# Rebalancing of the attention pipeline across the scalar and vector engines: placement of the probability copies, and the order of work within each engine's step

A Trainium2 kernel in raw Bass, reviewed for correctness before it was run.

## The reference

~~~python
import numpy as np
import jax
import jax.numpy as jnp
def _softmax(x, axis=-1):
    return jax.nn.softmax(x, axis=axis)
def _gelu(x):
    return jax.nn.gelu(x, approximate=True)
def _silu(x):
    return jax.nn.silu(x)
def _sigmoid(x):
    return jax.nn.sigmoid(x)
def _layernorm(x, axis=-1, eps=1e-05):
    m = jnp.mean(x, axis=axis, keepdims=True)
    v = jnp.var(x, axis=axis, keepdims=True)
    return (x - m) / jnp.sqrt(v + eps)
def _scatter_add(tgt, idx, src, axis=0):
    return tgt.at[idx].add(src)
def _segment_sum(src, seg, n):
    return jax.ops.segment_sum(src, seg, n)
kernel_name = 'mk_macaron_d2_jaxref_r8_1d0d26'
def setup_inputs(seed: int=0):
    np.random.seed(seed)
    _w = jnp.asarray
    def _L0_attn_setup():
        import jax, jax.numpy as jnp
        import numpy as np
        B, S, D = (4, 256, 128)
        key = jax.random.key(seed)
        k1, k2 = jax.random.split(key)
        x = jax.random.normal(k1, (B, S, D), dtype=jnp.float32)
        W = jax.random.normal(k2, (2 * D, D), dtype=jnp.float32) * 0.02
        return {'x': x, 'W': W}
    _L0_attn_in = _L0_attn_setup()
    def _L0_ffn_setup():
        import jax, jax.numpy as jnp
        import numpy as np
        BLOCK_SIZE = 32
        FP6_E2M3_MAX = 7.5
        def _build_fp6_e2m3_grid():
            vals = set()
            for bits in range(64):
                s = bits >> 5 & 1
                e = bits >> 3 & 3
                m = bits & 7
                v = m / 8.0 if e == 0 else (1.0 + m / 8.0) * 2.0 ** (e - 1)
                vals.add(-v if s else v)
            return np.array(sorted(vals), dtype=np.float32)
        _GRID = jnp.asarray(_build_fp6_e2m3_grid())
        def _nearest_on_grid(x, grid):
            idx = jnp.clip(jnp.searchsorted(grid, x), 0, grid.shape[0] - 1)
            idx_lo = jnp.maximum(idx - 1, 0)
            v_hi = grid[idx]
            v_lo = grid[idx_lo]
            return jnp.where(jnp.abs(x - v_lo) <= jnp.abs(x - v_hi), v_lo, v_hi)
        def _mx_quantize(t, eps=1e-30):
            rows, K = t.shape
            blocks = t.reshape(rows, K // BLOCK_SIZE, BLOCK_SIZE)
            scales = jnp.maximum(jnp.max(jnp.abs(blocks), axis=-1) / FP6_E2M3_MAX, eps)
            q = _nearest_on_grid(blocks / scales[..., None], _GRID)
            return (q, scales)
        key = jax.random.key(seed)
        k1, k2, k3 = jax.random.split(key, 3)
        x = jax.random.normal(k1, (8, 1024, 128), dtype=jnp.float32)
        weight = jax.random.normal(k2, (128, 128), dtype=jnp.float32) * 0.02
        bias = jax.random.normal(k3, (128,), dtype=jnp.float32) * 0.02
        return {'x': x, 'weight': weight, 'bias': bias}
    _L0_ffn_in = _L0_ffn_setup()
    def _L1_attn_setup():
        import jax, jax.numpy as jnp
        import numpy as np
        from jax import lax
        D_MODEL = 128
        D_INNER = 2 * D_MODEL
        D_STATE = 16
        D_CONV = 4
        DT_RANK = 64
        DT_MIN = 0.001
        DT_MAX = 0.1
        BATCH = 4
        SEQ = 256
        key = jax.random.key(seed)
        ks = jax.random.split(key, 8)
        s = lambda fan_in: 1.0 / np.sqrt(fan_in)
        x = jax.random.normal(ks[0], (BATCH, SEQ, D_MODEL), dtype=jnp.float32)
        W_in = jax.random.uniform(ks[1], (D_MODEL, 2 * D_INNER), jnp.float32, -s(D_MODEL), s(D_MODEL))
        conv_w = jax.random.uniform(ks[2], (D_INNER, 1, D_CONV), jnp.float32, -s(D_CONV), s(D_CONV))
        conv_b = jax.random.uniform(ks[3], (D_INNER,), jnp.float32, -s(D_CONV), s(D_CONV))
        W_x = jax.random.uniform(ks[4], (D_INNER, DT_RANK + 2 * D_STATE), jnp.float32, -s(D_INNER), s(D_INNER))
        W_dt = jax.random.uniform(ks[5], (DT_RANK, D_INNER), jnp.float32, -s(DT_RANK), s(DT_RANK))
        b_dt = jax.random.uniform(ks[6], (D_INNER,), jnp.float32, -s(DT_RANK), s(DT_RANK))
        A_log = jnp.log(jnp.broadcast_to(jnp.arange(1, D_STATE + 1, dtype=jnp.float32), (D_INNER, D_STATE)))
        D_param = jnp.ones((D_INNER,), dtype=jnp.float32)
        W_out = jax.random.uniform(ks[7], (D_INNER, D_MODEL), jnp.float32, -s(D_INNER), s(D_INNER))
        return {'x': x, 'W_in': W_in, 'conv_w': conv_w, 'conv_b': conv_b, 'W_x': W_x, 'W_dt': W_dt, 'b_dt': b_dt, 'A_log': A_log, 'D_param': D_param, 'W_out': W_out}
    _L1_attn_in = _L1_attn_setup()
    def _L1_ffn_setup():
        import jax, jax.numpy as jnp
        import numpy as np
        B, T, DIM = (2, 256, 128)
        H, DH, E, K = (16, 64, 8, 2)
        key = jax.random.key(seed)
        ks = jax.random.split(key, 7)
        s = 0.02
        return {'x': jax.random.normal(ks[0], (B, T, DIM), jnp.float32), 'Wq': jax.random.normal(ks[1], (H, DH, DIM), jnp.float32) * s, 'Wk': jax.random.normal(ks[2], (H, DH, DIM), jnp.float32) * s, 'Wv': jax.random.normal(ks[3], (E, DH, DIM), jnp.float32) * s, 'Ws': jax.random.normal(ks[4], (H, E, DIM), jnp.float32) * s, 'Wd': jax.random.normal(ks[5], (H, E, DIM), jnp.float32) * s, 'Wo': jax.random.normal(ks[6], (E, DIM, DH), jnp.float32) * s}
    _L1_ffn_in = _L1_ffn_setup()
    _d = {'L0_attn_x': _L0_attn_in['x'], 'L0_attn_W': _L0_attn_in['W'], 'L0_ffn_weight': _L0_ffn_in['weight'], 'L0_ffn_bias': _L0_ffn_in['bias'], 'L1_attn_W_in': _L1_attn_in['W_in'], 'L1_attn_conv_w': _L1_attn_in['conv_w'], 'L1_attn_conv_b': _L1_attn_in['conv_b'], 'L1_attn_W_x': _L1_attn_in['W_x'], 'L1_attn_W_dt': _L1_attn_in['W_dt'], 'L1_attn_b_dt': _L1_attn_in['b_dt'], 'L1_attn_A_log': _L1_attn_in['A_log'], 'L1_attn_D_param': _L1_attn_in['D_param'], 'L1_attn_W_out': _L1_attn_in['W_out'], 'L1_ffn_Wq': _L1_ffn_in['Wq'], 'L1_ffn_Wk': _L1_ffn_in['Wk'], 'L1_ffn_Wv': _L1_ffn_in['Wv'], 'L1_ffn_Ws': _L1_ffn_in['Ws'], 'L1_ffn_Wd': _L1_ffn_in['Wd'], 'L1_ffn_Wo': _L1_ffn_in['Wo']}
    _x0 = _d['L0_attn_x']
    _d['L0_attn_x'] = jax.random.normal(jax.random.fold_in(jax.random.key(seed), 1), (8, 512, 128), dtype=_x0.dtype)
    del _x0
    return _d
def reference(L0_attn_x, L0_attn_W, L0_ffn_weight, L0_ffn_bias, L1_attn_W_in, L1_attn_conv_w, L1_attn_conv_b, L1_attn_W_x, L1_attn_W_dt, L1_attn_b_dt, L1_attn_A_log, L1_attn_D_param, L1_attn_W_out, L1_ffn_Wq, L1_ffn_Wk, L1_ffn_Wv, L1_ffn_Ws, L1_ffn_Wd, L1_ffn_Wo):
    def _L0_attn_ref(x, W):
        import jax, jax.numpy as jnp
        import numpy as np
        B, S, D = (4, 256, 128)
        d = x.shape[-1]
        kv = x @ W.T
        K, V = (kv[..., :d], kv[..., d:])
        n = x.shape[-2]
        causal = jnp.tril(jnp.ones((n, n), dtype=bool))
        mask = jnp.where(causal, jnp.float32(0.0), -jnp.inf).astype(x.dtype)
        scores = jnp.einsum('bqd,bkd->bqk', x, K) + mask
        attn = jax.nn.softmax(scores, axis=-1)
        return x + jnp.einsum('bqk,bkd->bqd', attn, V)
    def _L0_ffn_ref(x, weight, bias):
        import jax, jax.numpy as jnp
        import numpy as np
        BLOCK_SIZE = 32
        FP6_E2M3_MAX = 7.5
        def _build_fp6_e2m3_grid():
            vals = set()
            for bits in range(64):
                s = bits >> 5 & 1
                e = bits >> 3 & 3
                m = bits & 7
                v = m / 8.0 if e == 0 else (1.0 + m / 8.0) * 2.0 ** (e - 1)
                vals.add(-v if s else v)
            return np.array(sorted(vals), dtype=np.float32)
        _GRID = jnp.asarray(_build_fp6_e2m3_grid())
        def _nearest_on_grid(x, grid):
            idx = jnp.clip(jnp.searchsorted(grid, x), 0, grid.shape[0] - 1)
            idx_lo = jnp.maximum(idx - 1, 0)
            v_hi = grid[idx]
            v_lo = grid[idx_lo]
            return jnp.where(jnp.abs(x - v_lo) <= jnp.abs(x - v_hi), v_lo, v_hi)
        def _mx_quantize(t, eps=1e-30):
            rows, K = t.shape
            blocks = t.reshape(rows, K // BLOCK_SIZE, BLOCK_SIZE)
            scales = jnp.maximum(jnp.max(jnp.abs(blocks), axis=-1) / FP6_E2M3_MAX, eps)
            q = _nearest_on_grid(blocks / scales[..., None], _GRID)
            return (q, scales)
        batch_shape = x.shape[:-1]
        in_features = x.shape[-1]
        x2 = x.astype(jnp.float32).reshape(-1, in_features)
        w2 = weight.astype(jnp.float32)
        xq, xs = _mx_quantize(x2)
        wq, ws = _mx_quantize(w2)
        xd = (xq * xs[..., None]).reshape(x2.shape)
        wd = (wq * ws[..., None]).reshape(w2.shape)
        out = xd @ wd.T + bias
        return out.reshape(*batch_shape, -1)
    def _L1_attn_ref(x, W_in, conv_w, conv_b, W_x, W_dt, b_dt, A_log, D_param, W_out):
        import jax, jax.numpy as jnp
        import numpy as np
        from jax import lax
        D_MODEL = 128
        D_INNER = 2 * D_MODEL
        D_STATE = 16
        D_CONV = 4
        DT_RANK = 64
        DT_MIN = 0.001
        DT_MAX = 0.1
        BATCH = 4
        SEQ = 256
        xz = x @ W_in
        x_branch, z_branch = jnp.split(xz, 2, axis=-1)
        xc = jnp.pad(x_branch.transpose(0, 2, 1), ((0, 0), (0, 0), (D_CONV - 1, 0)))
        xc = lax.conv_general_dilated(xc, conv_w, (1,), 'VALID', dimension_numbers=('NCH', 'OIH', 'NCH'), feature_group_count=D_INNER)
        xc = xc + conv_b[None, :, None]
        x_conv = jax.nn.silu(xc.transpose(0, 2, 1))
        x_dbl = x_conv @ W_x
        dt_low = x_dbl[..., :DT_RANK]
        Bm = x_dbl[..., DT_RANK:DT_RANK + D_STATE]
        Cm = x_dbl[..., DT_RANK + D_STATE:]
        dt = jax.nn.sigmoid(dt_low @ W_dt + b_dt) * (DT_MAX - DT_MIN) + DT_MIN
        dt = jnp.maximum(dt, 0.0001)
        A = -jnp.exp(A_log)
        def step(h, inp):
            dt_t, B_t, C_t, x_t = inp
            dA = jnp.exp(dt_t[:, :, None] * A[None])
            h = dA * h + (dt_t * x_t)[:, :, None] * B_t[:, None, :]
            y_t = jnp.sum(h * C_t[:, None, :], axis=-1)
            return (h, y_t)
        h0 = jnp.zeros((x.shape[0], D_INNER, D_STATE), dtype=x.dtype)
        _, ys = lax.scan(step, h0, (dt.swapaxes(0, 1), Bm.swapaxes(0, 1), Cm.swapaxes(0, 1), x_conv.swapaxes(0, 1)))
        y = ys.swapaxes(0, 1)
        y = y + x_conv * D_param
        y = y * jax.nn.silu(z_branch)
        return y @ W_out
    def _L1_ffn_ref(x, Wq, Wk, Wv, Ws, Wd, Wo):
        import jax, jax.numpy as jnp
        import numpy as np
        B, T, DIM = (2, 256, 128)
        H, DH, E, K = (16, 64, 8, 2)
        scale = DH ** (-0.5)
        q = jnp.einsum('btc,hdc->bhtd', x, Wq)
        k = jnp.einsum('btc,hdc->bhtd', x, Wk)
        gate_v = jnp.einsum('btc,hec->bthe', x, Ws)
        w, sel = jax.lax.top_k(gate_v, K)
        wsig = jax.nn.sigmoid(w)
        oh = jax.nn.one_hot(sel, E, dtype=x.dtype)
        mix_v = jnp.einsum('bthk,bthke->bthe', wsig, oh)
        proj_v = jnp.einsum('btc,edc->bted', x, Wv)
        v = jnp.einsum('bthe,bted->bhtd', mix_v, proj_v)
        scores = jnp.einsum('bhid,bhjd->bhij', q * scale, k)
        probs = jax.nn.softmax(scores, axis=-1)
        attn = jnp.einsum('bhij,bhjd->bihd', probs, v)
        gate_o = jnp.einsum('btc,hec->bthe', x, Wd)
        _, sel_o = jax.lax.top_k(gate_o, K)
        mask_o = jax.nn.one_hot(sel_o, E, dtype=x.dtype).sum(axis=3)
        res = jnp.einsum('bthe,bthd,efd->bthf', mask_o, attn, Wo)
        return res.sum(axis=2)
    x = L0_attn_x
    x = x + 0.5 * _L0_ffn_ref(_layernorm(x, axis=-1), L0_ffn_weight, L0_ffn_bias)
    x = x + _L0_attn_ref(_layernorm(x, axis=-1), L0_attn_W)
    x = x + 0.5 * _L0_ffn_ref(_layernorm(x, axis=-1), L0_ffn_weight, L0_ffn_bias)
    x = x + 0.5 * _L1_ffn_ref(_layernorm(x, axis=-1), L1_ffn_Wq, L1_ffn_Wk, L1_ffn_Wv, L1_ffn_Ws, L1_ffn_Wd, L1_ffn_Wo)
    x = x + _L1_attn_ref(_layernorm(x, axis=-1), L1_attn_W_in, L1_attn_conv_w, L1_attn_conv_b, L1_attn_W_x, L1_attn_W_dt, L1_attn_b_dt, L1_attn_A_log, L1_attn_D_param, L1_attn_W_out)
    x = x + 0.5 * _L1_ffn_ref(_layernorm(x, axis=-1), L1_ffn_Wq, L1_ffn_Wk, L1_ffn_Wv, L1_ffn_Ws, L1_ffn_Wd, L1_ffn_Wo)
    return x
_drawn_inputs = setup_inputs
def setup_inputs(seed=0):
    import zlib
    import numpy as np
    out = dict(_drawn_inputs(seed))
    spreads = {'L1_attn_D_param': (1.0, 0.6)}
    factors = {'L0_ffn_bias': 3.847,
     'L1_attn_W_in': 2.726,
     'L1_attn_conv_w': 3.43,
     'L1_attn_conv_b': 4.406,
     'L1_attn_W_x': 8.0,
     'L1_attn_W_dt': 8.0,
     'L1_attn_b_dt': 23.723,
     'L1_attn_A_log': 8.0,
     'L1_attn_W_out': 2.701,
     'L1_ffn_Wq': 8.0,
     'L1_ffn_Wk': 8.0,
     'L1_ffn_Wv': 8.0,
     'L1_ffn_Ws': 8.0,
     'L1_ffn_Wd': 8.0,
     'L1_ffn_Wo': 8.0}
    for name, (base, spread) in spreads.items():
        noise = np.random.default_rng([zlib.crc32(name.encode()), seed]).standard_normal(out[name].shape)
        drawn = base * np.exp(spread * noise) if base else spread * noise
        out[name] = jnp.asarray(drawn.astype(out[name].dtype))
    for name, factor in factors.items():
        out[name] = (out[name] * factor).astype(out[name].dtype)
    return out
~~~

## The kernel before

This version passed the check below.

Parts that the change does not touch are left out, as marked.

~~~python
from contextlib import ExitStack
import concourse.bass as bass
from concourse import mybir
F32 = mybir.dt.float32
F32R = mybir.dt.float32r
U32 = mybir.dt.uint32
ALU = mybir.AluOpType
ACT = mybir.ActivationFunctionType
X = mybir.AxisListType.X
P = 128
LN_EPS = 1e-5
NEG = -3.0e38
QBLOCK = 32
FP6_MAX = 7.5
ROUND = 1.5 * 2.0 ** 20
DT_MIN, DT_MAX = 0.001, 0.1
def macaron_kernel(nc, x, L0_W, L0_w, L0_b, W_in, conv_w, conv_b, W_x, W_dt, b_dt, A_log, D_par,
                   W_out, Wq, Wk, Wv, Ws, Wd, Wo, out):
    B, S, D = x.shape
    J = S // P
    H, DH, _ = Wq.shape
    E = Wv.shape[0]
    DI = conv_w.shape[0]
    HALVES = DI // P
    NS = A_log.shape[1]
    RANK = W_dt.shape[0]
    XD = W_x.shape[1]
    CONV = conv_w.shape[2]
    NQ = D // QBLOCK
    JOBS = 2 * B + 3
    TV = P // E
    TO = P // H
    GV = S // TV
    GO = S // TO
    ctx = ExitStack()
    with ctx:
        def sb(name, shape, dt=F32, at=ctx):
            return at.enter_context(nc.sbuf_tensor(name, shape, dt))
        sems = {}
        def sem(name):
            if name not in sems:
                sems[name] = ctx.enter_context(nc.semaphore(name))
            return sems[name]
        ps = ctx.enter_context(nc.psum_tensor("ps", [P, 8, 512], F32))
        def zero_semaphores():
# ... lines 46 to 49 left out
        v_d = nc.dram_tensor("v_d", (JOBS, S, H * DH), F32).ap()
        x_in = nc.dram_tensor("x_in", (JOBS, S, D), F32).ap()
        x_res = nc.dram_tensor("x_res", (JOBS, S, D), F32).ap()
        pv_d = nc.dram_tensor("pv_d", (S, E * DH), F32).ap()
        mix_d = nc.dram_tensor("mix_d", (S, E * H), F32).ap()
        at_d = nc.dram_tensor("at_d", (JOBS, S, H * DH), F32).ap()
        mo_d = nc.dram_tensor("mo_d", (JOBS, S, H * E), F32).ap()
# ... lines 57 to 82 left out
        def links(eng, name):
            s, n = sem(name), [0]
            def link(ins):
                n[0] += 1
                ins.then_inc(s, 1)
                eng.wait_ge(s, n[0])
            return link
        def layer_norm(dve, link, xb, k, tag, bufs, part=None, done=None):
            stats, mv = bufs["stats"], bufs["mv"]
# ... lines 92 to 113 left out
        QUANT_PARTS = 15
        def quantise_part(dve, link, src, q, i, done):
# ... lines 116 to 118 left out
            def wide(a):
                return a.rearrange("p (n a) -> p n a", a=1).broadcast_to([P, n, QBLOCK])
            if i == 0:
                link(dve.tensor_reduce(sc, src, X, ALU.max, apply_absolute_value=True))
# ... lines 123 to 150 left out
        with ExitStack() as ph:
# ... lines 152 to 174 left out
            with nc.Block() as block:
# ... lines 176 to 215 left out
                def _(act):
# ... lines 217 to 223 left out
                    for h in range(H):
# ... lines 225 to 229 left out
                        if h >= 1:
                            act.wait_ge(sem("A_lo"), h)
                    for n, (_, dst) in enumerate(turns):
                        act.wait_ge(sem("turned"), n + 1)
                        act.activation(dst, ps[:, n % 2, 0:D], ACT.Copy).then_inc(sem("turn_out"), 1)
                    act.wait_ge(sem("blank"), 16 * (J * (H * (DH + E) + D) // S))
                @block.tensor
                def _(pe):
                    pe.wait_ge(sem("weights"), 16 * len(loads))
                    pe.wait_ge(sem("ident"), 1)
                    for h in range(H):
# ... lines 241 to 243 left out
                        pe.matmul(ps[:, 2 + h % 2, 0:D], w_raw["Wq"][o * DH:(o + 1) * DH, a, :],
                                  w_raw["Wk"][o * DH:(o + 1) * DH, a, :], start=True, stop=True).then_inc(sem("A_sum"), 1)
                    for n, (src, _) in enumerate(turns):
                        if n >= 2:
                            pe.wait_ge(sem("turn_out"), n - 1)
# ... lines 249 to 268 left out
        NCV, NCO = 8, 8
        VG, OG = GV // NCV, GO // NCO
        UNITS = H * J
        STEPS = UNITS + 6
        NB = 3
        QH = H // 4
        QW = QH * DH
        TOP_PARTS = 7
        UN = NS * HALVES
        NSC, NDC = 5, 3
        PIECES = {
            "post": [(4 + 2 * c, "omix", c) for c in range(NCO)] + [(21, "out", 0)],
            "prep": [(8, "norm", 0), (12, "gate", 0), (14, "gate", 1)] + [(22 + 2 * j, "value", j) for j in range(J)]
            + [(38 + 3 * c, "vmix", c) for c in range(NCV)],
            "front": [(19, "f_z", 0), (21, "f_lin", 0), (27, "f_norm", 0), (29, "f_key", 0), (30, "f_val", 0)]
            + [(32 + j, "f_score", j) for j in range(J)] + [((39, 40, 42, 43)[j], "f_turn", j) for j in range(J)]
            + [(45, "f_att", 0), (60, "f_z", 1), (62, "f_lin", 1)],
            "mamba": [(5, "m_norm", 0)] + [((6, 7, 9, 10)[c], "m_xz", c) for c in range(2 * HALVES)]
            + [(13, "m_dbl", 0)] + [(15 + 2 * c, "m_dt", c) for c in range(HALVES)] + [(UNITS, "m_out", 0)],
        }
        STEP_OF = {(what, c): step for pieces in PIECES.values() for step, what, c in pieces}
        NORM_AT, M_NORM_AT = 4, 1
        TOP_AT = (STEP_OF["gate", 1] + 2, 32)
        MIX_AT = TOP_AT[0] + 2 * TOP_PARTS
        CONV_AT, Z_AT, SILU_AT, DT_AT = 8, 13, 11, 19
        SCAN_AT = [22 + v * 38 // UN for v in range(UN)]
        PROJECT_AT = {h: J * h - 5 if h >= 2 else 0 for h in range(1, H + 1)}
        F_NORM_AT = (1, 24, 48)
        F_QUANT_AT = [[4 + i for i in range(QUANT_PARTS)], [51 + i // 2 for i in range(QUANT_PARTS)]]
        dbl_d = nc.dram_tensor("dbl_d", (2 * NS, S), F32).ap()
        with ExitStack() as ph:
            def t(name, shape, dt=F32):
                return sb("h_" + name, shape, dt, at=ph)
            x_prep = t("x_prep", [P, J, D])
            x_post = t("x_post", [P, J, D])
# ... lines 304 to 331 left out
            TB, VB, PB, EB = 2, 4, 5, 6
# ... lines 333 to 335 left out
                                    ("var_e", [P, J]), ("rstd", [P, J]), ("z", [P, J * NQ, QBLOCK]),
                                    ("p2", [P, J * NQ, QBLOCK]), ("mg", [P, J * NQ, QBLOCK]),
                                    ("t", [P, J * NQ, QBLOCK]), ("sc", [P, J * NQ]), ("rs", [P, J * NQ]),
                                    ("srcT", [P, S]), ("keyT", [P, S]), ("val", [P, J, D]), ("prob", [P, J, S]),
                                    ("probT", [P, J, S]), ("nmax", [P, J]), ("den", [P, J]), ("rden", [P, J])):
                    fb[name] = sb("f_" + name, shape, at=at)
            def mamba_buffers(at):
                for name, shape in (("x", [P, J, D]), ("nrm", [P, J, D]), ("nT", [P, S]), ("xpad", [P, HALVES, CONV - 1 + S]),
                                    ("zs", [P, HALVES, S]), ("conv", [P, HALVES, S]), ("th", [P, HALVES, S]),
                                    ("x_dbl", [XD, S]), ("decay", [P, NDC, S]), ("scan", [P, NSC, S]),
                                    ("b_rows", [P, 2, S]), ("c_rows", [P, 2, S]), ("y", [P, HALVES, S]),
                                    ("stats", [P, J, 6]), ("mv", [P, J, 2]), ("var_e", [P, J]), ("rstd", [P, J])):
                    mb[name] = sb("m_" + name, shape, at=at)
            def rows(a, s):
                return a[bass.ds(s, 1)].rearrange("a (j p) c -> p (a j) c", p=P)
            def turn(heads=None, prep=None, post=None, front=None, mamba=None, last=False):
                works = {"heads": heads, "prep": prep, "post": post, "front": front, "mamba": mamba}
                works = {name for name, s in works.items() if s is not None}
                projected = [h for h in range(1, H + 1) if ("prep" if h == H else "heads") in works]
                order = sorted(p for name in works & set(PIECES) for p in PIECES[name])
                assert all(a[0] < b[0] for a, b in zip(order, order[2:]))
                num = {(what, c): k + 1 for k, (_, what, c) in enumerate(order)}
                def by_act(v):
                    return "mamba" in works and (v % 2 == 1 or SCAN_AT[0] - 4 <= v < SCAN_AT[-1])
                def wait_probT(pe, v):
                    mine = [w for w in range(v + 1) if by_act(w) == by_act(v)]
                    pe.wait_ge(sem("probT_act" if by_act(v) else "probT_dve"), len(mine))
                def by_pool(v):
                    return v % 4 != 0
                def wait_drive(eng, v):
                    mine = [w for w in range(v + 1) if by_pool(w) == by_pool(v)]
                    eng.wait_ge(sem("drive_pool" if by_pool(v) else "drive_dve"), len(mine))
                def drive(eng, v):
                    n, h = divmod(v, HALVES)
                    if n == 0:
                        eng.wait_ge(sem("dtx"), 1)
                    eng.wait_ge(sem(f"b_in{n % 2}"), 16 * (n // 2 + 1))
                    if v >= NSC and v - NSC < HALVES:
                        eng.wait_ge(sem("read"), v - NSC + 1)
                    elif v >= NSC:
                        eng.wait_ge(sem("summed"), v - NSC - HALVES + 1)
                    eng.tensor_tensor(mb["scan"][:, v % NSC, :], mb["xpad"][:, h, CONV - 1:],
                                      mb["b_rows"][:, n % 2, :], ALU.mult).then_inc(sem("drive_pool" if by_pool(v) else "drive_dve"), 1)
                with nc.Block() as block:
                    @block.sync
                    def _(sp):
                        def v_load(q):
                            if q >= 2:
                                sp.wait_ge(sem("attended"), J * QH * (q - 1))
                            sp.dma_start(v_sb[:, q % 2, :, :], rows(v_d, heads)[:, :, q * QW:(q + 1) * QW]
                                         ).then_inc(sem(f"v_in{q}"), 16)
                        def att_store(q):
                            sp.wait_ge(sem("att"), QH * (q + 1))
                            sp.dma_start(rows(at_d, heads)[:, :, q * QW:(q + 1) * QW], att[:, q % 2, :, :]
                                         ).then_inc(sem(f"att_out{q % 2}"), 16)
                        def att2_load(c):
# ... lines 392 to 418 left out
                        def c_load(n):
                            if n >= 2:
                                sp.wait_ge(sem("read"), HALVES * (n - 1))
                            sp.dma_start(mb["c_rows"][:, n % 2, :], dbl_d[NS + n:NS + n + 1, :].broadcast_to([P, S])
                                         ).then_inc(sem(f"c_in{n % 2}"), 16)
                        if "prep" in works:
                            sp.dma_start(x_prep[:, :, :], rows(x_in, prep)).then_inc(sem("x_prep_in"), 16)
                        if "mamba" in works:
                            sp.dma_start(mb["x"][:, :, :], rows(x_res, mamba - B)).then_inc(sem("x_mamba_in"), 16)
                        if "front" in works:
                            sp.dma_start(fb["x"][:, :, :], rows(x, front - 1)).then_inc(sem("x_front_in"), 16)
                        for u in range(STEPS):
                            if "heads" in works:
                                for q in range(4):
                                    if u == (0, 0, J * QH + 4, 2 * J * QH + 4)[q]:
# ... lines 434 to 436 left out
                            if "post" in works:
# ... lines 438 to 445 left out
                                if u == STEP_OF["out", 0] + 3:
                                    sp.wait_ge(sem("x_post"), 1)
                                    sp.dma_start(out[B - 1:B].rearrange("a (j p) c -> p (a j) c", p=P) if last
                                                 else rows(x_res, post), x_post[:, :, :]).then_inc(sem("x_out"), 16)
                            if "mamba" in works:
                                if u == STEP_OF["m_dbl", 0] + 2:
                                    sp.wait_ge(sem("extra_free"), num["m_dbl", 0])
                                    sp.dma_start(dbl_d, mb["x_dbl"][RANK:XD, :]).then_inc(sem("dbl_out"), 16)
                                    sp.wait_ge(sem("dbl_out"), 16)
                                for n in range(NS):
                                    first = STEP_OF["m_dbl", 0] + 2
                                    if u == (first if n < 2 else SCAN_AT[HALVES * (n - 1) - 1]):
                                        b_load(n)
                                    if u == (first if n < 2 else SCAN_AT[HALVES * (n - 1) - 1] + 2):
                                        c_load(n)
                            if "prep" in works:
# ... lines 462 to 479 left out
                        if last:
                            sp.dma_start(out[0:B - 1], x_res[B + 1:2 * B]).then_inc(sem("x_out"), 16)
                        if "mamba" in works:
                            sp.wait_ge(sem("x_mamba"), 1)
                            sp.dma_start(rows(x_in, mamba), mb["x"][:, :, :]).then_inc(sem("x_out"), 16)
                        if "front" in works:
                            sp.wait_ge(sem("x_front"), 1)
                            sp.dma_start(rows(x_in, front), fb["x"][:, :, :]).then_inc(sem("x_out"), 16)
                        n_x = len(works & {"post", "mamba", "front"}) + last
                        if n_x:
                            sp.wait_ge(sem("x_out"), 16 * n_x)
                        if "heads" in works:
                            for o in range(2):
                                sp.wait_ge(sem(f"att_out{o}"), 32)
# ... lines 494 to 498 left out
                    def _(pool):
# ... lines 500 to 521 left out
                        def add(v):
                            h = v % HALVES
                            if v > HALVES:
                                pool.wait_ge(sem("summed"), v - HALVES - 1)
                            pool.wait_ge(sem("read"), v + 1)
                            pool.tensor_tensor(mb["y"][:, h, :], mb["y"][:, h, :], mb["scan"][:, v % NSC, :],
                                               ALU.add).then_inc(sem("summed"), 1)
                        for u in range(STEPS):
# ... lines 530 to 533 left out
                            if "prep" in works:
                                if u == NORM_AT + 1:
                                    layer_norm_power(pool, "ln", ln, 0)
                                for c in range(NCV):
                                    if u == STEP_OF["vmix", c] - 2:
                                        mix_diag_of(c)
                            if "front" in works:
                                for k in range(3):
                                    if u == F_NORM_AT[k] + 1:
                                        layer_norm_power(pool, "f_ln", fb, k)
                            if "mamba" in works:
                                if u == 0:
                                    for h in range(HALVES):
                                        ins = pool.memset(mb["xpad"][:, h, 0:CONV - 1], 0.0)
                                    ins.then_inc(sem("pad"), 1)
                                if u == M_NORM_AT + 1:
                                    layer_norm_power(pool, "m_ln", mb, 0)
                                for v in range(UN):
                                    if u == SCAN_AT[v] - 1 and by_pool(v):
                                        drive(pool, v)
                                for v in range(HALVES, UN):
                                    if u == SCAN_AT[v] + 1:
                                        add(v)
                    @block.tensor
                    def _(pe):
                        def three_passes(out_, left, right):
                            for k, (l, r) in enumerate(((0, 0), (1, 0), (0, 1))):
                                ins = pe.matmul(out_, left(l), right[:, r, :], start=(k == 0), stop=(k == 2))
                            return ins
                        def project(h):
                            n = projected.index(h)
# ... lines 565 to 572 left out
                        def scores(u):
                            h, j = divmod(u, J)
                            if u == 0:
                                pe.wait_ge(sem("nT_now"), 1)
                            if j == 0 and h >= 1:
                                pe.wait_ge(sem("q_lo"), h)
                            if u >= 2:
# ... lines 580 to 696 left out
                        for u in range(STEPS):
                            if "heads" in works:
                                if 2 <= u < UNITS + 2:
                                    turn_probs(u - 2)
                                if u < UNITS:
                                    scores(u)
                            for h in projected:
                                if u == PROJECT_AT[h]:
                                    project(h)
                            if "heads" in works and 3 <= u < UNITS + 3:
                                attend(u - 3)
                            for k, (step, what, c) in enumerate(order):
                                if step == u:
                                    piece(k, what, c)
                    @block.scalar
                    def _(act):
                        def take_q(h):
                            act.wait_ge(sem("projected"), projected.index(h) + 1)
                            if h >= 2 and "heads" in works:
                                act.wait_ge(sem("score"), J * (h - 1))
                            act.activation(qT[:, h % 2, 0, :], ps[:, PB, :], ACT.Copy).then_inc(sem("q_hi"), 1)
# ... lines 718 to 724 left out
                        def decay_of(v):
# ... lines 726 to 730 left out
                            act.activation(mb["decay"][:, v % NDC, :], mb["th"][:, h, :], ACT.Exp,
                                           scale=A_neg[:, h, n:n + 1]).then_inc(sem("decay"), 1)
                        def take(k, what, c):
                            act.wait_ge(sem("extra_full"), k + 1)
                            bank = ps[:, EB + k % 2, :]
# ... lines 736 to 759 left out
                            elif what == "m_norm":
                                ins = act.activation(mb["nT"][:, :], bank, ACT.Copy)
                            elif what == "m_xz" and c < HALVES:
                                ins = act.activation(mb["xpad"][:, c, CONV - 1:], bank, ACT.Copy)
                            elif what == "m_xz":
# ... lines 765 to 767 left out
                                ins = act.activation(mb["x_dbl"][:, :], bank[0:XD, :], ACT.Copy)
                            elif what == "m_dt":
                                act.wait_ge(sem("conv_silu"), 1)
                                ins = act.activation(mb["th"][:, c, :], bank, ACT.Tanh, bias=b_dt_h[:, c:c + 1], scale=0.5)
                            elif what in ("f_z", "f_norm"):
                                ins = act.activation(fb["srcT"][:, :], bank, ACT.Copy)
                            elif what == "f_lin":
                                ins = act.activation(fb["t"][:, :, :].rearrange("p n b -> p (n b)"), bank, ACT.Copy, scale=0.5)
                            elif what == "f_att":
                                ins = act.activation(fb["t"][:, :, :].rearrange("p n b -> p (n b)"), bank, ACT.Copy)
                            elif what == "f_key":
                                ins = act.activation(fb["keyT"][:, :], bank, ACT.Copy)
                            elif what == "f_val":
                                ins = act.activation(fb["val"][:, :, :].rearrange("p j c -> p (j c)"), bank, ACT.Copy)
                            elif what in ("f_score", "f_turn"):
                                w = (c + 1) * P
                                ins = act.activation(fb["prob" if what == "f_score" else "probT"][:, c, 0:w], bank[:, 0:w],
                                                     ACT.Copy)
                            else:
                                assert what == "m_out"
                                ins = act.activation(mb["nrm"][:, :, :].rearrange("p j c -> p (j c)"), bank, ACT.Copy)
                            ins.then_inc(sem("extra_free"), 1)
                        for u in range(STEPS):
                            if "heads" in works:
                                if 2 <= u < UNITS + 2 and by_act(u - 2):
                                    act.wait_ge(sem("turned"), u - 1)
                                    if u - 2 >= NB:
                                        act.wait_ge(sem("attended"), u - 1 - NB)
                                    act.activation(probT[:, (u - 2) % NB, :], ps[:, TB + u % 2, :], ACT.Copy
                                                   ).then_inc(sem("probT_act"), 1)
                                if u < UNITS:
                                    softmax(u)
                            for h in projected:
                                if u == PROJECT_AT[h] + 1:
                                    take_q(h)
                            for k, (step, what, c) in enumerate(order):
                                if step + 1 == u:
                                    take(k, what, c)
                            if "front" in works:
                                for j in range(J):
                                    if u == STEP_OF["f_score", j] + 4:
                                        w = (j + 1) * P
                                        act.wait_ge(sem("f_row_max"), j + 1)
                                        act.activation(fb["prob"][:, j, 0:w], fb["prob"][:, j, 0:w], ACT.Exp,
                                                       bias=fb["nmax"][:, j:j + 1],
                                                       accum_out=fb["den"][:, j:j + 1]).then_inc(sem("f_prob"), 1)
                            if "mamba" in works:
                                if u == SILU_AT - 1:
                                    act.wait_ge(sem("conv"), 1)
                                    act.activation(mb["th"][:, :, :], mb["conv"][:, :, :], ACT.Tanh,
                                                   scale=0.5).then_inc(sem("conv_tanh"), 1)
                                for v in range(UN):
                                    if u == SCAN_AT[v] - 1:
                                        decay_of(v)
                    @block.vector
                    def _(dve):
                        link = links(dve, "dve_chain")
                        def row_max(u):
                            h, j = divmod(u, J)
                            dve.wait_ge(sem("score"), u + 1)
                            dve.tensor_reduce(nmax[:, h, j:j + 1], ps[:, u % 2, :], X, ALU.max,
                                              negate=True).then_inc(sem("row_max"), 1)
                        def head_done(h):
                            q = h // QH
                            link(dve.reciprocal(rden[:, h, :], den[:, h, :]))
                            if h % QH == 0 and q >= 2:
                                dve.wait_ge(sem(f"att_out{q % 2}"), 16)
                            dve.wait_ge(sem("attended"), J * (h + 1))
# ... lines 836 to 840 left out
                        def top2(a, n):
                            r, i = divmod(n, TOP_PARTS)
                            JH = J * H
# ... lines 844 to 856 left out
                            elif i == 4:
                                link(dve.tensor_tensor(key, key, top, ALU.is_equal))
                            elif i == 5 and r == 0:
                                link(dve.tensor_copy(pick, key))
                            elif i == 5:
# ... lines 862 to 868 left out
                        def mix_gates():
# ... lines 870 to 874 left out
                            ins.then_inc(sem("mix"), 1)
                        def front_step(u):
                            x_, z, t_ = fb["x"], fb["z"], fb["t"][:, :, :].rearrange("p n b -> p (n b)")
                            flat = x_[:, :, :].rearrange("p j c -> p (j c)")
# ... lines 879 to 946 left out
                        def scan(v):
                            dve.wait_ge(sem("decay"), v + 1)
                            wait_drive(dve, v)
                            place = mb["scan"][:, v % NSC, :]
                            dve.tensor_tensor_scan(place, mb["decay"][:, v % NDC, :], place, 0.0,
                                                   ALU.mult, ALU.add).then_inc(sem("state"), 1)
                        def read(v):
                            n, h = divmod(v, HALVES)
                            dve.wait_ge(sem(f"c_in{n % 2}"), 16 * (n // 2 + 1))
                            dve.wait_ge(sem("state"), v + 1)
                            place = mb["scan"][:, v % NSC, :]
                            dve.tensor_tensor(mb["y"][:, h, :] if n == 0 else place, place, mb["c_rows"][:, n % 2, :],
                                              ALU.mult).then_inc(sem("read"), 1)
                        def gate_y():
                            dve.wait_ge(sem("summed"), UN - HALVES)
                            for h in range(HALVES):
                                ins = dve.scalar_tensor_tensor(out=mb["y"][:, h, :], in0=mb["conv"][:, h, :],
                                                               scalar=D_sb[:, h:h + 1], in1=mb["y"][:, h, :],
                                                               op0=ALU.mult, op1=ALU.add)
                            link(ins)
                            dve.tensor_tensor(mb["y"][:, :, :], mb["y"][:, :, :], mb["zs"][:, :, :],
                                              ALU.mult).then_inc(sem("y_gated"), 1)
                        if "heads" in works:
                            dve.tensor_copy(nT_now[:, :, :], nT_next[:, :, :]).then_inc(sem("nT_now"), 1)
                        for u in range(STEPS):
                            if "heads" in works:
                                if u >= 4 and (u - 4) % J == J - 1 and (u - 4) // J < H:
                                    head_done((u - 4) // J)
                                if 2 <= u < UNITS + 2 and not by_act(u - 2):
                                    dve.wait_ge(sem("turned"), u - 1)
                                    if u - 2 >= NB:
                                        dve.wait_ge(sem("attended"), u - 1 - NB)
                                    dve.tensor_copy(probT[:, (u - 2) % NB, :], ps[:, TB + u % 2, :]
                                                    ).then_inc(sem("probT_dve"), 1)
                                if u < UNITS:
                                    row_max(u)
                            for h in projected:
                                if u == PROJECT_AT[h] + 2:
                                    dve.wait_ge(sem("q_hi"), projected.index(h) + 1)
                                    dve.tensor_tensor(qT[:, h % 2, 1, :], ps[:, PB, :], qT[:, h % 2, 0, :].bitcast(F32),
                                                      ALU.subtract).then_inc(sem("q_lo"), 1)
                            if "prep" in works:
                                if u == STEP_OF["norm", 0] + 2:
                                    dve.wait_ge(sem("extra_free"), num["norm", 0])
                                    if "heads" in works:
                                        dve.wait_ge(sem("nT_now"), 1)
                                    link(dve.tensor_copy(nT_next[:, 0, :], nT[:, :]))
                                    dve.tensor_tensor(nT_next[:, 1, :], nT[:, :], nT_next[:, 0, :].bitcast(F32),
                                                      ALU.subtract).then_inc(sem("nT_split"), 1)
                                if u == NORM_AT:
                                    dve.wait_ge(sem("x_prep_in"), 16)
                                if NORM_AT <= u < NORM_AT + 3:
                                    layer_norm(dve, link, x_prep, 0, "ln", ln, part=u - NORM_AT, done=sem("normed"))
                                if u == TOP_AT[0]:
                                    dve.wait_ge(sem("extra_free"), num["gate", 1])
                                for a in range(2):
                                    if TOP_AT[a] <= u < TOP_AT[a] + 2 * TOP_PARTS - 1:
                                        top2(a, u - TOP_AT[a])
                                if u == MIX_AT:
                                    mix_gates()
                            if "post" in works and u == STEP_OF["out", 0] + 2:
                                dve.wait_ge(sem("extra_free"), num["out", 0])
                                dve.wait_ge(sem("x_post_in"), 16)
                                dve.tensor_tensor(x_post[:, :, :], x_post[:, :, :], out_half[:, :, :],
                                                  ALU.add).then_inc(sem("x_post"), 1)
                            if "front" in works:
                                front_step(u)
                            if "mamba" in works:
                                if u == M_NORM_AT:
                                    dve.wait_ge(sem("x_mamba_in"), 16)
                                if M_NORM_AT <= u < M_NORM_AT + 3:
                                    layer_norm(dve, link, mb["x"], 0, "m_ln", mb, part=u - M_NORM_AT,
                                               done=sem("m_normed"))
                                if u == CONV_AT:
                                    dve.wait_ge(sem("pad"), 1)
                                    dve.wait_ge(sem("extra_free"), num["m_xz", HALVES - 1])
                                for k in range(CONV):
                                    if u == CONV_AT + k // 2:
                                        conv_tap(k)
                                if u == Z_AT:
                                    dve.wait_ge(sem("extra_free"), num["m_xz", 2 * HALVES - 1])
                                    silu(mb["zs"][:, :, :], mb["y"][:, :, :], "z_silu")
                                if u == SILU_AT:
                                    dve.wait_ge(sem("conv_tanh"), 1)
                                    silu(mb["conv"][:, :, :], mb["th"][:, :, :], "conv_silu")
                                if u == DT_AT:
                                    step_size()
                                if u == DT_AT + 1:
                                    dve.wait_ge(sem("dt"), 1)
                                    dve.tensor_tensor(mb["xpad"][:, :, CONV - 1:], mb["th"][:, :, :], mb["conv"][:, :, :],
                                                      ALU.mult).then_inc(sem("dtx"), 1)
                                for v in range(UN):
                                    if u == SCAN_AT[v] + 1:
                                        read(v)
                                for v in range(UN):
                                    if u == SCAN_AT[v] - 1 and not by_pool(v):
                                        drive(dve, v)
                                for v in range(UN):
                                    if u == SCAN_AT[v]:
                                        scan(v)
                                if u == SCAN_AT[-1] + 3:
                                    gate_y()
                                if u == STEP_OF["m_out", 0] + 2:
                                    dve.wait_ge(sem("extra_free"), num["m_out", 0])
                                    dve.tensor_tensor(mb["x"][:, :, :], mb["x"][:, :, :], mb["nrm"][:, :, :],
                                                      ALU.add).then_inc(sem("x_mamba"), 1)
                zero_semaphores()
            with ExitStack() as f_scope:
                front_buffers(f_scope)
                turn(front=1)
                turn(front=2, prep=1)
                with nc.Fori(1, B - 1) as job:
                    turn(heads=job, prep=job + 1, post=job - 1, front=job + 2)
            with ExitStack() as m_scope:
                mamba_buffers(m_scope)
                with nc.Fori(B - 1, 2 * B + 1) as job:
                    turn(heads=job, prep=job + 1, post=job - 1, mamba=job + 2)
            turn(post=2 * B, last=True)
_INS = ['L0_attn_x', 'L0_attn_W', 'L0_ffn_weight', 'L0_ffn_bias', 'L1_attn_W_in', 'L1_attn_conv_w',
        'L1_attn_conv_b', 'L1_attn_W_x', 'L1_attn_W_dt', 'L1_attn_b_dt', 'L1_attn_A_log', 'L1_attn_D_param',
        'L1_attn_W_out', 'L1_ffn_Wq', 'L1_ffn_Wk', 'L1_ffn_Wv', 'L1_ffn_Ws', 'L1_ffn_Wd', 'L1_ffn_Wo']
def kernel(**inputs):
# ... lines 1069 to 1074 left out
    for name in _INS:
        a = _np.ascontiguousarray(inputs[name])
        arrays[f"in_{name}_dram"] = a
        args.append(nc.dram_tensor(f"in_{name}_dram", a.shape, _mybir.dt.from_np(a.dtype), kind="ExternalInput").ap())
    shape = inputs['L0_attn_x'].shape
    args.append(nc.dram_tensor("out_0_dram", shape, _mybir.dt.float32, kind="ExternalOutput").ap())
    macaron_kernel(nc, *args)
    r = _run(nc, [arrays], core_ids=[0])
    return r.results[0]["out_0_dram"]
~~~

## The change

The change shortens the stalls in the per-head attention pipeline. Every fourth transposed-probability copy moves from the vector to the scalar engine in the front turns. The scalar engine drains the extra PSUM banks at the start of its step, so the tensor engine gets them back sooner. The vector engine finishes a head one step earlier, after the row maximum, the front step and the scan reads, so the attention output bank is released before the next head needs it.

~~~diff
--- before.py
+++ after.py
@@ -355,9 +355,9 @@
                 order = sorted(p for name in works & set(PIECES) for p in PIECES[name])
                 assert all(a[0] < b[0] for a, b in zip(order, order[2:]))
                 num = {(what, c): k + 1 for k, (_, what, c) in enumerate(order)}
                 def by_act(v):
-                    return "mamba" in works and (v % 2 == 1 or SCAN_AT[0] - 4 <= v < SCAN_AT[-1])
+                    return v % 4 == 3 or "mamba" in works and (v % 2 == 1 or SCAN_AT[0] - 4 <= v < SCAN_AT[-1])
                 def wait_probT(pe, v):
                     mine = [w for w in range(v + 1) if by_act(w) == by_act(v)]
                     pe.wait_ge(sem("probT_act" if by_act(v) else "probT_dve"), len(mine))
                 def by_pool(v):
@@ -787,8 +787,11 @@
                                 assert what == "m_out"
                                 ins = act.activation(mb["nrm"][:, :, :].rearrange("p j c -> p (j c)"), bank, ACT.Copy)
                             ins.then_inc(sem("extra_free"), 1)
                         for u in range(STEPS):
+                            for k, (step, what, c) in enumerate(order):
+                                if step + 1 == u:
+                                    take(k, what, c)
                             if "heads" in works:
                                 if 2 <= u < UNITS + 2 and by_act(u - 2):
                                     act.wait_ge(sem("turned"), u - 1)
                                     if u - 2 >= NB:
@@ -799,11 +802,8 @@
                                     softmax(u)
                             for h in projected:
                                 if u == PROJECT_AT[h] + 1:
                                     take_q(h)
-                            for k, (step, what, c) in enumerate(order):
-                                if step + 1 == u:
-                                    take(k, what, c)
                             if "front" in works:
                                 for j in range(J):
                                     if u == STEP_OF["f_score", j] + 4:
                                         w = (j + 1) * P
@@ -969,10 +969,8 @@
                         if "heads" in works:
                             dve.tensor_copy(nT_now[:, :, :], nT_next[:, :, :]).then_inc(sem("nT_now"), 1)
                         for u in range(STEPS):
                             if "heads" in works:
-                                if u >= 4 and (u - 4) % J == J - 1 and (u - 4) // J < H:
-                                    head_done((u - 4) // J)
                                 if 2 <= u < UNITS + 2 and not by_act(u - 2):
                                     dve.wait_ge(sem("turned"), u - 1)
                                     if u - 2 >= NB:
                                         dve.wait_ge(sem("attended"), u - 1 - NB)
@@ -1003,15 +1001,21 @@
                                     if TOP_AT[a] <= u < TOP_AT[a] + 2 * TOP_PARTS - 1:
                                         top2(a, u - TOP_AT[a])
                                 if u == MIX_AT:
                                     mix_gates()
+                            if "front" in works:
+                                front_step(u)
+                            if "mamba" in works:
+                                for v in range(UN):
+                                    if u == SCAN_AT[v] + 1:
+                                        read(v)
+                            if "heads" in works and u >= 3 and (u - 3) % J == J - 1 and (u - 3) // J < H:
+                                head_done((u - 3) // J)
                             if "post" in works and u == STEP_OF["out", 0] + 2:
                                 dve.wait_ge(sem("extra_free"), num["out", 0])
                                 dve.wait_ge(sem("x_post_in"), 16)
                                 dve.tensor_tensor(x_post[:, :, :], x_post[:, :, :], out_half[:, :, :],
                                                   ALU.add).then_inc(sem("x_post"), 1)
-                            if "front" in works:
-                                front_step(u)
                             if "mamba" in works:
                                 if u == M_NORM_AT:
                                     dve.wait_ge(sem("x_mamba_in"), 16)
                                 if M_NORM_AT <= u < M_NORM_AT + 3:
@@ -1034,11 +1038,8 @@
                                 if u == DT_AT + 1:
                                     dve.wait_ge(sem("dt"), 1)
                                     dve.tensor_tensor(mb["xpad"][:, :, CONV - 1:], mb["th"][:, :, :], mb["conv"][:, :, :],
                                                       ALU.mult).then_inc(sem("dtx"), 1)
-                                for v in range(UN):
-                                    if u == SCAN_AT[v] + 1:
-                                        read(v)
                                 for v in range(UN):
                                     if u == SCAN_AT[v] - 1 and not by_pool(v):
                                         drive(dve, v)
                                 for v in range(UN):
~~~

## The check

The check is the build for the chip, then a run in the instruction-level simulator with its race detector on. The run must end, and the outputs must be finite and agree with the reference within bounds. The ways it can end:

A. it passes
B. a data race: two accesses to the same memory (SBUF, PSUM or DRAM) that nothing orders, a PSUM bank conflict among them
C. a semaphore race: a wait that different increments can meet, or an increment or clear that is not ordered with a wait and can change what the wait sees
D. deadlock or hang: instructions wait on each other for ever, whether the build finds the cycle, the simulator stops, or the run times out
E. NaN or inf turns up in an output or on the way
F. wrong values: finite, but they differ from the reference by more than the check allows
G. a read of memory that was never written or still holds another tile's data, or an access out of bounds
H. the build refuses the kernel: no space, an operand or instruction that the hardware rules do not allow, or a check of the builder such as low-precision accumulation
I. the chip stops the program with an error

## The review, before the run

Constants: J=4, H=16, UNITS=64, STEPS=70, NB=3, UN=32, SCAN_AT runs from 22 to 58.

**`by_act` counts.** In mamba turns `v % 4 == 3` is already odd, so the predicate is unchanged there. In the other turns v=3,7,…,63 move to ACT. `wait_probT`, the ACT copy and the DVE copy all use the same predicate, so the 16 `probT_act` and 48 `probT_dve` increments match their waits. Slot reuse is still guarded by `attended >= u-1-NB` on both engines. Safe.

**`take` moved to the front of the ACT step.** `take` at step u needs the PE piece of step u-1. Such a piece cannot depend on softmax(u), because scores(u) follows it on PE. The order assertion still puts take(k-2) no later than the step of piece k. In the visible code, `m_dt` waits for `conv_silu` from DVE step 11, well before ACT step 16. No new cycle is found.

**`read(v)` moved earlier in the step.** It still precedes the step's drives and scan. The first read is at step 23, after the last use of `y` as a temporary at step 13. Safe.

**`head_done` moved from step 4h+7 to 4h+6: deadlock.** It waits for attend(4h+3) in PE step 4h+6. That needs probT(4h+3), copied by ACT in step 4h+5. Row_max(4h+6) has already run on DVE, and `front_step` with `f_row_max` now comes before it. The `att_out` waits of heads 8 and 12 concern stores whose heads finished about 20 steps earlier. No cycle.

**`head_done`: the read of `den`.** This place deserves the least trust. Its first instruction is `link(dve.reciprocal(rden[:, h, :], den[:, h, :]))`. The line `dve.wait_ge(sem("attended"), J * (h + 1))` comes only after it. The read therefore relies on waits made earlier on DVE to be behind the ACT softmax that writes the sums.

- For h ≤ 14, row_max(4h+6) precedes it. That waits for scores(4h+6), which reuses the bank of softmax(4h+4). The four columns are ordered.
- For h=15, head_done runs at step 66, and there is no row_max after step 63. Row_max(63) proves only softmax(61).
- The last probability copy on DVE is now v=62 at step 64, with `turned >= 63`. That proves turn_probs(62), hence softmax(62). Copy 63 is on ACT in every turn with heads, since 63 % 4 == 3.
- Softmax(63) writes `den[:, 15, 3]`, and nothing seen on DVE follows it.

The old order had cover in both kinds of turn. In front turns DVE itself copied v=63 at step 65, and `turned >= 64` lay behind softmax(63). In mamba turns head_done(15) ran at step 67. The step-66 wait `dve.wait_ge(sem("extra_free"), num["m_out", 0])` came first, and its `take` is at ACT step 65, after softmax(63).

Both are lost. In mamba turns head_done(15) now sits before the `m_out` wait inside step 66. In front turns the `f_lin` 1 take is at ACT step 63, now ahead of softmax(63), so waiting for it proves nothing either. The reciprocal on DVE and the accumulator write on ACT have no semaphore path between them. This is first reached in the first turn with heads, job 1.

In time, softmax(63) probably ends first, since DVE still waits for the transpose of unit 62 and copies 512 columns. Values may well be right, but a happens-before detector should report the pair. If the read did come early in job 1, the column would be unwritten.

**PSUM.** Banks 2 and 3 alternate, with each transpose behind the copy two units earlier. `head_done` reads bank 4 after its `attended` wait. Releasing that bank earlier does not weaken the guard.

**Build and numerics.** There are no new tiles, semaphores, shapes or dtypes. The copies are the same, on another engine.

Chances: A 14%, B 73%, C 2%, D 4%, E 2%, F 2%, G 2%, H 1%, I 0%.

Forecast: B

## The result

The version failed with a data race.

~~~text
RaceCondition: Single-core race (core 0)
READ(h_den) without proper synchronization with prior op WRITE(h_den) which is Activation instruction #263, but this READ is only synchronized with Activation instructions through #262.
Prior Instruction I-3409 : ACT Activation wait:S[turned]>=61 out=[dt.float32@h_prob_set:[[1536, 128], [1, 512]], dt.float32@h_den_set+63:[[64, 128], [1, 1]]] in=[dt.float32@ps_set+512:[[4096, 128], [1, 512]], dt.float32@h_nmax_set+63:[[64, 128], [1, 1]], 1, 0] func=ActivationFunctionType.Exp  update:S[prob]++1
Current Instruction I-4009 : DVE Reciprocal out=[dt.float32@h_rden_set+60:[[64, 128], [1, 4]]] in=[dt.float32@h_den_set+60:[[64, 128], [1, 4]]]  update:S[dve_chain]++1
~~~

## The repair

A later version passed the same check. Against the failing version:

~~~diff
--- before.py
+++ after.py
@@ -823,18 +823,19 @@
                     def _(dve):
                         link = links(dve, "dve_chain")
                         def row_max(u):
                             h, j = divmod(u, J)
                             dve.wait_ge(sem("score"), u + 1)
                             dve.tensor_reduce(nmax[:, h, j:j + 1], ps[:, u % 2, :], X, ALU.max,
                                               negate=True).then_inc(sem("row_max"), 1)
                         def head_done(h):
                             q = h // QH
+                            dve.wait_ge(sem("prob"), J * (h + 1))
                             link(dve.reciprocal(rden[:, h, :], den[:, h, :]))
                             if h % QH == 0 and q >= 2:
                                 dve.wait_ge(sem(f"att_out{q % 2}"), 16)
                             dve.wait_ge(sem("attended"), J * (h + 1))
                             dve.tensor_tensor(
                                 att[:, q % 2, :, h % QH * DH:(h % QH + 1) * DH],
                                 ps[:, VB, :].rearrange("p (j d) -> p j d", j=J)[:, :, h % 2 * DH:(h % 2 + 1) * DH],
                                 rden[:, h, :].rearrange("p (j a) -> p j a", a=1).broadcast_to([P, J, DH]),
                                 ALU.mult).then_inc(sem("att"), 1)
~~~

## Why

**The pair.** The write is `out=...dt.float32@h_den_set+63`, and 63 = 15·4 + 3. It is the accumulator output of the exponential for unit 63, which is head 15, row block 3. The read is `in=[dt.float32@h_den_set+60:[[64, 128], [1, 4]]]`, the four columns of head 15. That is the first instruction of `head_done(15)`: `link(dve.reciprocal(rden[:, h, :], den[:, h, :]))`.

**No wait of its own.** In `head_done` the line `dve.wait_ge(sem("attended"), J * (h + 1))` stands after the reciprocal. The read of `den` therefore depended on waits that happened to come earlier in the DVE stream. Before the change these were enough for head 15, at step 67:

- In front turns DVE copied unit 63 at step 65 and waited for `turned` at 64. The transpose of unit 63 comes after its softmax.
- In mamba turns ACT made that copy. At step 66 DVE waited for `num["m_out", 0]`, and ACT drains that piece at step 65, after softmax 63.

**How the change removed the cover.**

- `v % 4 == 3` in `by_act` gives copy 63 to ACT in front turns too. The last probability copy on DVE is unit 62, with `turned` at 63, which proves softmax 62 only.
- `head_done` moves from `u - 4` to `u - 3`, so head 15 is finished at step 66. It also stands ahead of the block holding the `m_out` wait of that step.
- `take` moves ahead of `softmax(u)` in the ACT step. The `f_lin` 1 drain at step 63 now precedes softmax 63, so waiting for it no longer orders the softmax.

Heads 0 to 14 remain covered by `row_max(4h+6)`, assuming the score bank is guarded by the softmax two units back. That guard is in lines left out. For head 15 there is no `row_max` after step 63.

The message fits: DVE is ordered "through #262" and the writer is #263, one short. In a front turn, #262 would be the `f_lin` 1 drain directly before softmax 63, if the left-out part of `front_step` waits for it.

**The repair.** One added line removes the race: `dve.wait_ge(sem("prob"), J * (h + 1))` before the reciprocal. The report shows that the writing activation carries `update:S[prob]++1`. One increment per unit makes J·(h+1) = 64 for head 15, reached only when softmax 63 has completed. This is a direct writer-to-reader edge, so it is a cure and not a silenced check. It also makes every head's read of `den` independent of borrowed waits.

It adds no cycle in the lines printed: softmax 63 needs `row_max(63)` at DVE step 63 and `turned` at 61, both before step 66. The version with it passed. Every other line of that diff is context. The copy placement, drain order and earlier step of `head_done` all stay.

**Not settled.** The report does not name the turn. No run separates the three edits. Keeping `head_done` at step 67 would restore the `m_out` cover in mamba turns, but was not run. Nothing shows whether a wrong value was ever read.

## On a chip

The hazard is real on a chip: the Trainium skill's architecture overview says that the engines run independent instruction streams ordered only by semaphores, and no semaphore path joined this write to this read. A DVE that got ahead would take an unwritten column, or one left by an earlier job, and scale row block 3 of head 15 by a wrong denominator. Whether the timing would ever let it get ahead is not shown; ACT may well finish first every time.

## The review in hindsight

The review was right, down to the pair of instructions. The deciding step was to ask of `head_done` which earlier wait covers its first read, since `attended` is waited for only afterwards. It then counted the last head apart from the others: "The last probability copy on DVE is now v=62 at step 64, with `turned >= 63`. That proves turn_probs(62), hence softmax(62)." The missing column it named, `den[:, 15, 3]`, is offset 63 in the report, and the order it found stops one softmax short.

It also compared old and new cover separately for front and mamba turns, which showed that none of the former waits still stood between softmax 63 and the reciprocal. It further separated timing from ordering, saying that values may well be right while the detector still objects.

Some supports rested on lines left out, among them that scores(4h+6) waits for softmax(4h+4). That one concerns heads 0 to 14 and did not bear on the forecast. No flaw that bears on the forecast shows.

## What to carry to other kernels

When work moves between engines or to another step, list for each moved instruction which wait orders each of its operands, and check whether that wait moved too. A wait placed after an instruction does not protect that instruction's reads. Treat the last trip separately, because the next unit's waits that cover earlier trips do not exist there. Where an operand is ordered only through other work's waits, give it a wait on its writer's own semaphore, as the repair did.
